# A change to a kernel

A Trainium2 kernel in raw Bass. Each change is traced through the code before it is run; then its result is given, and at the end why.

## The inputs

From the reference program:

~~~python
kernel_name = 'mk_dlrm_tower_d1_rec_r8_a15af1'
~~~

The reference program's inputs, by name, type and shape:

~~~text
r_dense_features: float32 [2048, 128]
ids: int32 [2048, 26]
tbl_0: float32 [1250, 128]
tbl_1: float32 [1000, 128]
tbl_2: float32 [1250, 128]
tbl_3: float32 [1000, 128]
tbl_4: float32 [12500, 128]
tbl_5: float32 [12500, 128]
tbl_6: float32 [12500, 128]
tbl_7: float32 [12500, 128]
tbl_8: float32 [125000, 128]
tbl_9: float32 [12500, 128]
tbl_10: float32 [1250, 128]
tbl_11: float32 [1000, 128]
tbl_12: float32 [12500, 128]
tbl_13: float32 [1250, 128]
tbl_14: float32 [1000, 128]
tbl_15: float32 [12500, 128]
tbl_16: float32 [12500, 128]
tbl_17: float32 [12500, 128]
tbl_18: float32 [1000, 128]
tbl_19: float32 [1000, 128]
tbl_20: float32 [1000, 128]
tbl_21: float32 [1000, 128]
tbl_22: float32 [1000, 128]
tbl_23: float32 [1000, 128]
tbl_24: float32 [1000, 128]
tbl_25: float32 [1000, 128]
W_top1: float32 [607, 512]
b_top1: float32 [512]
W_top2: float32 [512, 256]
b_top2: float32 [256]
W_top3: float32 [256, 1]
~~~

## The kernel

This version passes the check below.

~~~python
from contextlib import ExitStack
import concourse.bass as bass
from concourse import mybir
ALU = mybir.AluOpType
ACT = mybir.ActivationFunctionType
F32 = mybir.dt.float32
F32R = mybir.dt.float32r
I32 = mybir.dt.int32
P = 128
U = 2
BS = U * P
NOH = 8
S = 4
K = P // S
PAD = 32
OH_BUFS = 3
TB = 3
BANK = 512
def last_use(n, per_block, buffers):
    if n >= buffers:
        return per_block + n - buffers + 1
    before = [m for m in range(per_block) if m % buffers == n % buffers]
    return before[-1] + 1
def build_dlrm_tower(nc, dense, ids, ids_t, tables, w1, b1, w2, b2, w3, out):
    B, D = dense.shape
    F = len(tables)
    TG = F - NOH
    NB = B // BS
    VOH = tables[TG].shape[0]
    NCH = 8
    CR = VOH // NCH
    NG = TG + 1
    GROUPS = [(g, min(g + 4, NG)) for g in range(0, NG, 4)]
    OGROUPS = [(g, min(g + 2, NOH)) for g in range(0, NOH, 2)]
    NGR, NOG = len(GROUPS), len(OGROUPS)
    TILE_GROUPS = U * NGR
    TURNS = TILE_GROUPS + NOG
    TURN_ORDER = [(0, 0), (0, 1), ("oh", 0)] + [(0, g) for g in range(2, NGR)]
    TURN_ORDER += [("oh", g) for g in range(1, NOG)] + [(1, g) for g in range(NGR)]
    turn_use = {what: n for n, what in enumerate(TURN_ORDER)}
    TURNED_0 = NGR + NOG
    NPAIR = (F + 1) * F // 2
    PC = NPAIR // 3
    H1, H2 = w1.shape[1], w2.shape[1]
    N1, N2 = H1 // P, H2 // P
    SETS = BANK // PAD
    GB = K // SETS
    CPB = 4
    CGROUPS = [(c, min(c + CPB, F)) for c in range(0, F, CPB)]
    POSTS = len(CGROUPS) + 2
    assert D == P and NB * BS == B and CR * NCH == VOH and CR <= P and PC * 3 == NPAIR and PC <= P
    assert N1 * BS == NCH * D == 2 * H1 == N1 * H2
    assert all(t.shape[0] == VOH for t in tables[TG:])
    pair_at = [c * F - c * (c - 1) // 2 for c in range(F + 1)]
    with ExitStack() as ctx:
        def sb(name, shape, dt=F32):
            return ctx.enter_context(nc.sbuf_tensor(name, shape, dt))
        def psum(name):
            return ctx.enter_context(nc.psum_tensor(name, [P, BANK], F32))
        def sem(name):
            return ctx.enter_context(nc.semaphore(name))
        ones = sb("ones", [P, P])
        ident = sb("ident", [P, P])
        row_of = sb("row_of", [P, NCH], I32)
        idx = [sb(f"idx{u}", [P, F], I32) for u in range(U)]
        rows = [sb(f"rows{u}", [P, NG, D]) for u in range(U)]
        ids_bc = sb("ids_bc", [P, NOH, BS], I32)
        onehot = [sb(f"onehot{i}", [P, NCH, BS], F32R) for i in range(OH_BUFS)]
        raw = [sb(f"raw{i}", [P, N1 * BS]) for i in range(2)]
        h1 = raw[0][:].rearrange("p (n j) -> p n j", j=BS)
        tbl_raw = [raw[i][:].rearrange("p (c d) -> p c d", d=D) for i in range(2)]
        w_dense, w_dense2 = raw[0][:, 0:H1], raw[0][:, H1:2 * H1]
        w_pair_01 = raw[1][0:PC, :].rearrange("p (q n) -> p q n", n=H1)
        w_pair_2 = raw[0][0:PC, 0:H1]
        w2_raw = raw[1][:, 0:N1 * H2].rearrange("p (k n) -> p k n", n=H2)
        tbl_hi = [sb(f"tbl_hi{i}", [P, NCH, D], F32R) for i in range(NOH)]
        tbl_lo = [sb(f"tbl_lo{i}", [P, NCH, D], F32R) for i in range(NOH)]
        slot_flat = sb("slot_flat", [P, U, P * (F + 1) + PAD - F - 1])
        slot_t = slot_flat[:, :, 0:P * (F + 1)].rearrange("d u (j f) -> d u j f", f=F + 1)
        gram = sb("gram", [P, F, U * K])
        pairs = sb("pairs", [U * K, S, NPAIR])
        pairs_hi = sb("pairs_hi", [PC, 3, BS], F32R)
        pairs_lo = sb("pairs_lo", [PC, 3, BS], F32R)
        dense_hi = sb("dense_hi", [P, BS], F32R)
        dense_lo = sb("dense_lo", [P, BS], F32R)
        h1_hi = sb("h1_hi", [P, N1, BS], F32R)
        h1_lo = sb("h1_lo", [P, N1, BS], F32R)
        h2 = sb("h2", [P, N2, BS])
        y_row = sb("y_row", [1, BS])
        w_dense_hi = sb("w_dense_hi", [P, H1], F32R)
        w_dense_lo = sb("w_dense_lo", [P, H1], F32R)
        w_pair_hi = sb("w_pair_hi", [PC, 3, H1], F32R)
        w_pair_lo = sb("w_pair_lo", [PC, 3, H1], F32R)
        w2_hi = sb("w2_hi", [P, N1, H2], F32R)
        w2_lo = sb("w2_lo", [P, N1, H2], F32R)
        w3_sb = sb("w3_sb", [P, N2])
        b1_sb = sb("b1_sb", [P, N1])
        b2_sb = sb("b2_sb", [P, N2])
        turn_bank = [psum(f"turn_bank{i}") for i in range(TB)]
        gram_bank = psum("gram_bank")
        post_bank = [psum(f"post_bank{i}") for i in range(2)]
        mlp_bank = [psum(f"mlp_bank{i}") for i in range(2)]
        idx_landed = [sem(f"idx_landed{u}") for u in range(U)]
        dense_landed = [sem(f"dense_landed{u}") for u in range(U)]
        rows_landed = [[sem(f"rows_landed{u}_{g}") for g in range(NGR)] for u in range(U)]
        ids_bc_landed = sem("ids_bc_landed")
        tbl_landed = [sem(f"tbl_landed{i}") for i in range(2)]
        w1_landed = sem("w1_landed")
        w2_landed = sem("w2_landed")
        vectors_landed = sem("vectors_landed")
        out_stored = sem("out_stored")
        ones_made = sem("ones_made")
        consts_made = sem("consts_made")
        pads_made = sem("pads_made")
        w_dense_made = sem("w_dense_made")
        w_hi_made = sem("w_hi_made")
        w_lo_made = sem("w_lo_made")
        hi_made = sem("hi_made")
        lo_made = sem("lo_made")
        onehot_made = sem("onehot_made")
        turned = sem("turned")
        picked = sem("picked")
        turn_copied = sem("turn_copied")
        dense_hi_made = sem("dense_hi_made")
        dense_lo_made = sem("dense_lo_made")
        gram_made = sem("gram_made")
        gram_copied = sem("gram_copied")
        post_made = sem("post_made")
        post_copied = sem("post_copied")
        pairs_hi_made = sem("pairs_hi_made")
        l1_made = sem("l1_made")
        h1_made = sem("h1_made")
        h1_lo_made = sem("h1_lo_made")
        l2_made = sem("l2_made")
        h2_made = sem("h2_made")
        l3_made = sem("l3_made")
        y_made = sem("y_made")
        sp_passed = sem("sp_passed")
        pool_passed = sem("pool_passed")
        pe_passed = sem("pe_passed")
        block = ctx.enter_context(nc.Block())
        @block.sync
        def _(sp):
            def load_idx(b, u):
                sp.dma_start(idx[u][:], ids[bass.ds(b * BS + u * P, P), :]).then_inc(idx_landed[u], 16)
            def load_dense(b, u):
                sp.dma_start(rows[u][:, 0, :],
                             dense[bass.ds(b * BS + u * P, P), :]).then_inc(dense_landed[u], 16)
            def load_ids_bc(b):
                src = ids_t[TG:F, bass.ds(b * BS, BS)].partition_broadcast(P)
                sp.dma_start(ids_bc[:], src).then_inc(ids_bc_landed, 16)
            load_idx(0, 0)
            load_dense(0, 0)
            load_idx(0, 1)
            load_ids_bc(0)
            for i in range(NOH):
                if i >= 2:
                    sp.wait_ge(lo_made, i - 1)
                src = tables[TG + i].rearrange("(c p) d -> p c d", p=CR)
                sp.dma_start(tbl_raw[i % 2][0:CR], src).then_inc(tbl_landed[i % 2], 16)
            load_dense(0, 1)
            sp.dma_start(w3_sb[:], w3).then_inc(vectors_landed, 16)
            sp.dma_start(b1_sb[:], b1).then_inc(vectors_landed, 16)
            sp.dma_start(b2_sb[:], b2).then_inc(vectors_landed, 16)
            with sp.Fori(1, NB) as b:
                for u in range(U):
                    for g in range(NGR):
                        lo, hi = GROUPS[g]
                        sp.wait_ge(rows_landed[u][g], b * 16 * (hi - max(lo, 1)))
                        sp.sem_inc(sp_passed, 1)
                    load_idx(b, u)
                    sp.wait_ge(turned, (b - 1) * TILE_GROUPS + u * NGR + 1)
                    load_dense(b, u)
                    if u == 0:
                        sp.wait_ge(onehot_made, b * NOH)
                        load_ids_bc(b)
        @block.gpsimd
        def _(pool):
            nc.gpsimd.memset(ones[:], 1.0).then_inc(ones_made, 1)
            pool.wait_ge(ones_made, 1)
            nc.gpsimd.affine_select(out=ident[:], in_=ones[:], compare_op=ALU.is_equal, fill=0.0, base=0,
                                    pattern=[[-1, P]], channel_multiplier=1).then_inc(consts_made, 1)
            nc.gpsimd.iota(row_of[:], pattern=[[CR, NCH]], base=0, channel_multiplier=1).then_inc(consts_made, 1)
            def gather(b, first):
                for u in range(U):
                    pool.wait_ge(idx_landed[u], (b + 1) * 16)
                    for g, (lo, hi) in enumerate(GROUPS):
                        if not first:
                            pool.wait_ge(turned, (b - 1) * TILE_GROUPS + u * NGR + g + 1)
                            pool.sem_inc(pool_passed, 1)
                        for slot in range(max(lo, 1), hi):
                            t = slot - 1
                            nc.gpsimd.indirect_dma_start(
                                rows[u][:, slot, :], None, tables[t],
                                bass.IndirectOffsetOnAxis(ap=idx[u][:, t:t + 1], axis=0),
                            ).then_inc(rows_landed[u][g], 16)
            gather(0, True)
            with pool.Fori(1, NB) as b:
                gather(b, False)
        @block.tensor
        def _(pe):
            def turn_tile(b, u, first, groups=range(NGR)):
                for g in groups:
                    lo, hi = GROUPS[g]
                    n = turn_use[u, g]
                    if lo == 0:
                        pe.wait_ge(dense_landed[u], (b + 1) * 16)
                    pe.wait_ge(rows_landed[u][g], (b + 1) * 16 * (hi - max(lo, 1)))
                    if not first or n >= TB:
                        pe.wait_ge(turn_copied, (b - 1) * TURNS + last_use(n, TURNS, TB))
                    for slot in range(lo, hi):
                        j = slot - lo
                        mm = nc.tensor.transpose(turn_bank[n % TB][:, j * P:(j + 1) * P],
                                                 rows[u][:, slot, :], ident[:])
                    mm.then_inc(turned, 1)
            def pick(b, first, groups=range(NOG)):
                for g in groups:
                    lo, hi = OGROUPS[g]
                    n = turn_use["oh", g]
                    if not first or n >= TB:
                        pe.wait_ge(turn_copied, (b - 1) * TURNS + last_use(n, TURNS, TB))
                    for i in range(lo, hi):
                        pe.wait_ge(onehot_made, b * NOH + i + 1)
                        if first:
                            pe.wait_ge(lo_made, i + 1)
                        for c in range(NCH):
                            for part in (tbl_hi, tbl_lo):
                                mm = nc.tensor.matmul(
                                    turn_bank[n % TB][:, (i - lo) * BS:(i - lo + 1) * BS],
                                    part[i][0:CR, c, :], onehot[i % OH_BUFS][0:CR, c, :],
                                    start=(c == 0 and part is tbl_hi), stop=(c == NCH - 1 and part is tbl_lo))
                        mm.then_inc(picked, 1)
            def gram_tile(b, u, first, banks=range(GB)):
                pe.wait_ge(turn_copied, b * TURNS + (TURNS if u else TURNED_0))
                for h in banks:
                    if not first or u or h:
                        pe.wait_ge(gram_copied, (b * U + u) * GB + h)
                    for k in range(SETS):
                        for s in range(S):
                            at = s * K + h * SETS + k
                            mm = nc.tensor.matmul(gram_bank[s * PAD:(s + 1) * PAD, k * PAD:k * PAD + F],
                                                  slot_flat[:, u, at * (F + 1):at * (F + 1) + PAD],
                                                  slot_t[:, u, at, 0:F],
                                                  start=True, stop=True, tile_position=(0, s * PAD))
                    mm.then_inc(gram_made, 1)
            def turn_gram(b, first, groups=range(len(CGROUPS))):
                for n in groups:
                    lo, hi = CGROUPS[n]
                    if n == 0:
                        pe.wait_ge(gram_copied, (b + 1) * U * GB)
                    if not first or n >= 2:
                        pe.wait_ge(post_copied, (b - 1) * POSTS + last_use(n, POSTS, 2))
                        pe.sem_inc(pe_passed, 1)
                    for c in range(lo, hi):
                        mm = nc.tensor.transpose(post_bank[n % 2][0:U * K, (c - lo) * P:(c - lo + 1) * P],
                                                 gram[:, c, :], ident[:])
                    mm.then_inc(post_made, 1)
            def turn_pairs(b):
                pe.wait_ge(post_copied, b * POSTS + len(CGROUPS))
                pe.sem_inc(pe_passed, 1)
                for i, chunks in enumerate(((0, 1), (2,))):
                    n = len(CGROUPS) + i
                    for j, q in enumerate(chunks):
                        for s in range(S):
                            at = j * BS + s * U * K
                            mm = nc.tensor.transpose(post_bank[n % 2][0:PC, at:at + U * K],
                                                     pairs[:, s, q * PC:(q + 1) * PC], ident[0:U * K, 0:U * K])
                    mm.then_inc(post_made, 1)
            def split_product(dst, w_hi, w_lo, x_hi, x_lo, start, stop):
                nc.tensor.matmul(dst, w_hi, x_hi, start=start, stop=False)
                nc.tensor.matmul(dst, w_hi, x_lo, start=False, stop=False)
                return nc.tensor.matmul(dst, w_lo, x_hi, start=False, stop=stop)
            def layer1(b, first):
                if first:
                    pe.wait_ge(w_lo_made, 4)
                    pe.wait_ge(vectors_landed, 3 * 16)
                pe.wait_ge(dense_lo_made, b + 1)
                pe.wait_ge(post_copied, (b + 1) * POSTS)
                for n in range(N1):
                    if not first and n == 0:
                        pe.wait_ge(h2_made, b * N2)
                    if not first and n == 2:
                        pe.wait_ge(y_made, b)
                    dst = mlp_bank[n // 2][:, (n % 2) * BS:(n % 2 + 1) * BS]
                    at = slice(n * P, (n + 1) * P)
                    split_product(dst, w_dense_hi[:, at], w_dense_lo[:, at], dense_hi[:], dense_lo[:], True, False)
                    for q in range(3):
                        mm = split_product(dst, w_pair_hi[:, q, at], w_pair_lo[:, q, at],
                                           pairs_hi[:, q, :], pairs_lo[:, q, :], False, q == 2)
                    if n % 2:
                        mm.then_inc(l1_made, 1)
            def layer2(b, parts=range(N2)):
                for m in parts:
                    for k in range(N1):
                        if m == 0:
                            pe.wait_ge(h1_lo_made, b * N1 + max(k, 1) + 1)
                        at = slice(m * P, (m + 1) * P)
                        mm = split_product(mlp_bank[0][:, m * BS:(m + 1) * BS], w2_hi[:, k, at], w2_lo[:, k, at],
                                           h1_hi[:, k, :], h1_lo[:, k, :], k == 0, k == N1 - 1)
                if m == N2 - 1:
                    mm.then_inc(l2_made, 1)
            def layer3(b):
                for k in range(N2):
                    pe.wait_ge(h2_made, b * N2 + k + 1)
                    mm = nc.tensor.matmul(mlp_bank[1][0:1, 0:BS], w3_sb[:, k:k + 1], h2[:, k, :],
                                          start=(k == 0), stop=(k == N2 - 1))
                mm.then_inc(l3_made, 1)
            pe.wait_ge(consts_made, 1)
            turn_tile(0, 0, True, range(0, 2))
            pick(0, True, range(0, 1))
            turn_tile(0, 0, True, range(2, NGR))
            pick(0, True, range(1, NOG))
            pe.wait_ge(pads_made, 1)
            gram_tile(0, 0, True)
            turn_tile(0, 1, True)
            gram_tile(0, 1, True, range(0, 1))
            def body(b, second):
                turn_tile(b, 0, False, range(0, 2))
                pick(b, False, range(0, 1))
                gram_tile(b - 1, 1, second, range(1, GB))
                turn_tile(b, 0, False, range(2, NGR))
                turn_gram(b - 1, second, range(0, 5))
                pick(b, False, range(1, 2))
                turn_gram(b - 1, second, range(5, len(CGROUPS)))
                pick(b, False, range(2, NOG))
                turn_pairs(b - 1)
                gram_tile(b, 0, False, range(0, 1))
                layer1(b - 1, second)
                gram_tile(b, 0, False, range(1, GB))
                turn_tile(b, 1, False, range(0, 2))
                layer2(b - 1, range(0, 1))
                turn_tile(b, 1, False, range(2, 3))
                layer2(b - 1, range(1, N2))
                turn_tile(b, 1, False, range(3, NGR))
                layer3(b - 1)
                gram_tile(b, 1, False, range(0, 1))
            body(1, True)
            with pe.Fori(2, NB) as b:
                body(b, False)
            gram_tile(NB - 1, 1, False, range(1, GB))
            turn_gram(NB - 1, False)
            turn_pairs(NB - 1)
            layer1(NB - 1, False)
            layer2(NB - 1)
            layer3(NB - 1)
        @block.scalar
        def _(act):
            def copy_tile(b, u, first, groups=range(NGR)):
                if not first and 0 in groups:
                    act.wait_ge(gram_made, ((b - 1) * U + u + 1) * GB)
                    act.wait_ge(dense_lo_made, b)
                for g in groups:
                    lo, hi = GROUPS[g]
                    n = turn_use[u, g]
                    act.wait_ge(turned, b * TILE_GROUPS + u * NGR + g + 1)
                    src = turn_bank[n % TB][:, 0:(hi - lo) * P].rearrange("d (f j) -> d j f", j=P)
                    nc.scalar.copy(slot_t[:, u, :, lo:hi], src).then_inc(turn_copied, 1)
            def copy_picked(b, first, groups):
                if not first and 0 in groups:
                    act.wait_ge(gram_made, b * U * GB)
                for g in groups:
                    lo, hi = OGROUPS[g]
                    n = turn_use["oh", g]
                    act.wait_ge(picked, b * NOH + hi)
                    dst = slot_t[:, :, :, NG + lo:NG + hi]
                    src = turn_bank[n % TB][:, 0:(hi - lo) * BS].rearrange("d (f u j) -> d u j f", u=U, j=P)
                    nc.scalar.copy(dst, src).then_inc(turn_copied, 1)
            def copy_dense(b, first):
                act.wait_ge(turn_copied, b * TURNS + turn_use[1, 0] + 1)
                if not first:
                    act.wait_ge(l1_made, b * (N1 // 2))
                src = slot_t[:, :, :, 0].rearrange("d u (s k) -> d s u k", s=S)
                dst = dense_hi[:].rearrange("d (s u k) -> d s u k", s=S, u=U)
                nc.scalar.copy(dst, src).then_inc(dense_hi_made, 1)
            def relu1(b):
                for n in range(N1):
                    if n % 2 == 0:
                        act.wait_ge(l1_made, b * (N1 // 2) + n // 2 + 1)
                    src = mlp_bank[n // 2][:, (n % 2) * BS:(n % 2 + 1) * BS]
                    nc.scalar.activation(h1[:, n, :], src, ACT.Relu, bias=b1_sb[:, n:n + 1])
                    nc.scalar.activation(h1_hi[:, n, :], src, ACT.Relu, bias=b1_sb[:, n:n + 1]).then_inc(h1_made, 1)
            def relu2(b):
                act.wait_ge(l2_made, b + 1)
                for m in range(N2):
                    nc.scalar.activation(h2[:, m, :], mlp_bank[0][:, m * BS:(m + 1) * BS],
                                         ACT.Relu, bias=b2_sb[:, m:m + 1]).then_inc(h2_made, 1)
            def store_y(b, first):
                act.wait_ge(l3_made, b + 1)
                if not first:
                    act.wait_ge(out_stored, b * 16)
                src = mlp_bank[1][0:1, 0:BS].rearrange("o (s u k) -> o s u k", s=S, u=U)
                dst = y_row[:].rearrange("o (u s k) -> o s u k", s=S, u=U)
                nc.scalar.copy(dst, src).then_inc(y_made, 1)
                act.wait_ge(y_made, b + 1)
                act.dma_start(out[bass.ds(b * BS, BS), :].rearrange("j o -> o j"), y_row[:]).then_inc(out_stored, 16)
            for i in range(NOH):
                act.wait_ge(tbl_landed[i % 2], (i // 2 + 1) * 16)
                nc.scalar.copy(tbl_hi[i][0:CR], tbl_raw[i % 2][0:CR]).then_inc(hi_made, 1)
                if i == 2:
                    copy_tile(0, 0, True, range(0, 2))
                if i == 4:
                    copy_picked(0, True, range(0, 1))
            copy_tile(0, 0, True, range(2, NGR))
            copy_picked(0, True, range(1, NOG))
            act.wait_ge(lo_made, NOH)
            act.dma_start(w_dense, w1[0:D, :]).then_inc(w1_landed, 16)
            act.dma_start(w_dense2, w1[D + NPAIR:2 * D + NPAIR, :]).then_inc(w1_landed, 16)
            w1_pair = w1[D:D + NPAIR, :].rearrange("(c p) n -> p c n", p=PC)
            act.dma_start(w_pair_01, w1_pair[:, 0:2, :]).then_inc(w1_landed, 16)
            copy_tile(0, 1, True, range(0, 2))
            act.wait_ge(w_dense_made, 1)
            nc.scalar.copy(w_dense_hi[:], w_dense).then_inc(w_hi_made, 1)
            nc.scalar.copy(w_pair_hi[:, 0:2, :], w_pair_01).then_inc(w_hi_made, 1)
            act.wait_ge(w_lo_made, 1)
            act.dma_start(w_pair_2, w1_pair[:, 2, :]).then_inc(w1_landed, 16)
            act.wait_ge(w_lo_made, 2)
            act.dma_start(w2_raw, w2.rearrange("(k p) n -> p k n", p=P)).then_inc(w2_landed, 16)
            copy_tile(0, 1, True, range(2, NGR))
            copy_dense(0, True)
            act.wait_ge(w1_landed, 4 * 16)
            nc.scalar.copy(w_pair_hi[:, 2, :], w_pair_2).then_inc(w_hi_made, 1)
            act.wait_ge(w2_landed, 16)
            nc.scalar.copy(w2_hi[:], w2_raw).then_inc(w_hi_made, 1)
            def body(b, second):
                copy_tile(b, 0, False, range(0, 2))
                copy_picked(b, False, range(0, 1))
                copy_tile(b, 0, False, range(2, NGR))
                copy_picked(b, False, range(1, NOG))
                relu1(b - 1)
                copy_tile(b, 1, False, range(0, 3))
                relu2(b - 1)
                copy_tile(b, 1, False, range(3, NGR))
                store_y(b - 1, second)
                copy_dense(b, False)
            act.wait_ge(w_lo_made, 3)
            body(1, True)
            with act.Fori(2, NB) as b:
                body(b, False)
            relu1(NB - 1)
            relu2(NB - 1)
            store_y(NB - 1, False)
            act.wait_ge(out_stored, NB * 16)
        @block.vector
        def _(dve):
            def make_onehot(b, i, first):
                if i == 0:
                    dve.wait_ge(ids_bc_landed, (b + 1) * 16)
                if not first or i >= OH_BUFS:
                    dve.wait_ge(picked, (b - 1) * NOH + last_use(i, NOH, OH_BUFS))
                nc.vector.tensor_tensor(
                    onehot[i % OH_BUFS][0:CR], ids_bc[0:CR, i:i + 1, :].to_broadcast([CR, NCH, BS]),
                    row_of[0:CR, :].unsqueeze(2).to_broadcast([CR, NCH, BS]), ALU.is_equal,
                ).then_inc(onehot_made, 1)
            def copy_gram(b, u, h):
                dve.wait_ge(gram_made, (b * U + u) * GB + h + 1)
                src = gram_bank[:].rearrange("p (k c) -> p c k", c=PAD)[:, 0:F, :]
                at = u * K + h * SETS
                nc.vector.tensor_copy(gram[:, :, at:at + SETS], src).then_inc(gram_copied, 1)
            def pack_pairs(b, groups=range(len(CGROUPS))):
                for n in groups:
                    lo, hi = CGROUPS[n]
                    dve.wait_ge(post_made, b * POSTS + n + 1)
                    for c in range(lo, hi):
                        src = post_bank[n % 2][0:U * K, (c - lo) * P:(c - lo + 1) * P]
                        src = src.rearrange("p (s a) -> p s a", a=PAD)[:, :, c + 1:F + 1]
                        cp = nc.vector.tensor_copy(pairs[:, :, pair_at[c]:pair_at[c + 1]], src)
                    cp.then_inc(post_copied, 1)
            def split_pairs(b):
                for i, (lo, hi) in enumerate(((0, 2), (2, 3))):
                    n = len(CGROUPS) + i
                    dve.wait_ge(post_made, b * POSTS + n + 1)
                    src = post_bank[n % 2][0:PC, 0:(hi - lo) * BS].rearrange("p (q j) -> p q j", j=BS)
                    nc.vector.tensor_copy(pairs_hi[:, lo:hi, :], src).then_inc(pairs_hi_made, 1)
                    dve.wait_ge(pairs_hi_made, b * 2 + i + 1)
                    nc.vector.tensor_tensor(pairs_lo[:, lo:hi, :], src, pairs_hi[:, lo:hi, :].bitcast(F32),
                                            ALU.subtract).then_inc(post_copied, 1)
            def split_dense(b):
                dve.wait_ge(dense_hi_made, b + 1)
                nc.vector.tensor_tensor(
                    dense_lo[:].rearrange("d (s u k) -> d s u k", s=S, u=U),
                    slot_t[:, :, :, 0].rearrange("d u (s k) -> d s u k", s=S),
                    dense_hi[:].bitcast(F32).rearrange("d (s u k) -> d s u k", s=S, u=U),
                    ALU.subtract).then_inc(dense_lo_made, 1)
            def split_h1(b):
                for n in range(N1):
                    dve.wait_ge(h1_made, b * N1 + n + 1)
                    nc.vector.tensor_tensor(h1_lo[:, n, :], h1[:, n, :], h1_hi[:, n, :].bitcast(F32),
                                            ALU.subtract).then_inc(h1_lo_made, 1)
            nc.vector.memset(slot_flat[:, :, P * (F + 1):], 0.0).then_inc(pads_made, 1)
            dve.wait_ge(consts_made, 2)
            for i in range(NOH):
                dve.wait_ge(hi_made, i + 1)
                nc.vector.tensor_tensor(tbl_lo[i][0:CR], tbl_raw[i % 2][0:CR],
                                        tbl_hi[i][0:CR].bitcast(F32), ALU.subtract).then_inc(lo_made, 1)
                if i < OH_BUFS:
                    make_onehot(0, i, True)
            for i in range(OH_BUFS, NOH):
                make_onehot(0, i, True)
            def split_weight(i, lo, hi, whole):
                dve.wait_ge(w_hi_made, i + 1)
                nc.vector.tensor_tensor(lo, whole, hi.bitcast(F32), ALU.subtract).then_inc(w_lo_made, 1)
            copy_gram(0, 0, 0)
            dve.wait_ge(w1_landed, 3 * 16)
            nc.vector.tensor_tensor(w_dense, w_dense, w_dense2, ALU.add).then_inc(w_dense_made, 1)
            copy_gram(0, 0, 1)
            split_weight(0, w_dense_lo[:], w_dense_hi[:], w_dense)
            split_weight(1, w_pair_lo[:, 0:2, :], w_pair_hi[:, 0:2, :], w_pair_01)
            for i in range(OH_BUFS):
                make_onehot(1, i, False)
            split_dense(0)
            copy_gram(0, 1, 0)
            split_weight(2, w_pair_lo[:, 2, :], w_pair_hi[:, 2, :], w_pair_2)
            split_weight(3, w2_lo[:], w2_hi[:], w2_raw)
            def steps(b, last):
                make_onehot(b, OH_BUFS, False)
                copy_gram(b - 1, 1, 1)
                pack_pairs(b - 1, range(0, 4))
                make_onehot(b, OH_BUFS + 1, False)
                pack_pairs(b - 1, range(4, 5))
                for i in range(OH_BUFS + 2, min(OH_BUFS + 3, NOH)):
                    make_onehot(b, i, False)
                pack_pairs(b - 1, range(5, len(CGROUPS)))
                for i in range(OH_BUFS + 3, NOH):
                    make_onehot(b, i, False)
                split_pairs(b - 1)
                copy_gram(b, 0, 0)
                split_h1(b - 1)
                copy_gram(b, 0, 1)
                if not last:
                    for i in range(OH_BUFS):
                        make_onehot(b + 1, i, False)
                split_dense(b)
                copy_gram(b, 1, 0)
            with dve.Fori(1, NB - 1) as b:
                steps(b, False)
            steps(NB - 1, True)
            copy_gram(NB - 1, 1, 1)
            pack_pairs(NB - 1)
            split_pairs(NB - 1)
            split_h1(NB - 1)
def kernel(**inputs):
    import numpy as _np
    import concourse.bacc as _bacc
    from concourse import mybir as _mybir
    from concourse.bass_utils import run_bass_kernel_spmd as _run
    nc = _bacc.Bacc("TRN2", target_bir_lowering=False, num_devices=1)
    arrays = {}
    def given(name, array):
        a = _np.ascontiguousarray(array)
        arrays[f"in_{name}_dram"] = a
        return nc.dram_tensor(f"in_{name}_dram", a.shape, _mybir.dt.from_np(a.dtype), kind="ExternalInput").ap()
    dense = given("r_dense_features", inputs["r_dense_features"])
    ids = given("ids", inputs["ids"])
    ids_t = given("ids_t", _np.asarray(inputs["ids"]).T)
    tables = [given(f"tbl_{t}", inputs[f"tbl_{t}"]) for t in range(inputs["ids"].shape[1])]
    w1, w2 = given("W_top1", inputs["W_top1"]), given("W_top2", inputs["W_top2"])
    b1, b2, w3 = (given(n, _np.asarray(inputs[n]).reshape(-1, 128).T) for n in ("b_top1", "b_top2", "W_top3"))
    out = nc.dram_tensor("out_0_dram", (dense.shape[0], 1), _mybir.dt.float32, kind="ExternalOutput").ap()
    build_dlrm_tower(nc, dense, ids, ids_t, tables, w1, b1, w2, b2, w3, out)
    r = _run(nc, [arrays], core_ids=[0])
    return r.results[0]["out_0_dram"]
~~~

## The check

Each version is built for the chip and then run in the instruction-level simulator with its race detector on. The run must end, and the outputs must be finite and agree with the reference within bounds. A version can fail by a data race, a semaphore race, a deadlock, NaN or inf, wrong values, a read of memory that it has not written, or a refusal by the build. The simulator fills memory that was never written with NaN and refuses most reads of bytes that still belong to an earlier tile.

## Change 1, to the kernel above

~~~diff
--- before.py
+++ after.py
@@ -14,6 +14,7 @@
 K = P // S
 PAD = 32
 OH_BUFS = 3
+RAWS = 3
 TB = 3
 BANK = 512
 def last_use(n, per_block, buffers):
@@ -40,18 +41,19 @@
     turn_use = {what: n for n, what in enumerate(TURN_ORDER)}
     TURNED_0 = NGR + NOG
     NPAIR = (F + 1) * F // 2
-    PC = NPAIR // 3
+    pair_at = [c * F - c * (c - 1) // 2 for c in range(F + 1)]
+    CS = next(c for c in range(F) if NPAIR - pair_at[c] <= P)
+    FA, FB = pair_at[CS], NPAIR - pair_at[CS]
+    CHUNKS = [(0, FB), (FA, NPAIR), (FB, FA)]
     H1, H2 = w1.shape[1], w2.shape[1]
     N1, N2 = H1 // P, H2 // P
     SETS = BANK // PAD
     GB = K // SETS
-    CPB = 4
-    CGROUPS = [(c, min(c + CPB, F)) for c in range(0, F, CPB)]
-    POSTS = len(CGROUPS) + 2
-    assert D == P and NB * BS == B and CR * NCH == VOH and CR <= P and PC * 3 == NPAIR and PC <= P
+    JGROUPS = [(j, min(j + 4, F - CS)) for j in range(0, F - CS, 4)]
+    POSTS = len(JGROUPS) + 2
+    assert D == P and NB * BS == B and CR * NCH == VOH and CR <= P and CS <= F - CS and FA - FB <= FB
     assert N1 * BS == NCH * D == 2 * H1 == N1 * H2
     assert all(t.shape[0] == VOH for t in tables[TG:])
-    pair_at = [c * F - c * (c - 1) // 2 for c in range(F + 1)]
     with ExitStack() as ctx:
         def sb(name, shape, dt=F32):
             return ctx.enter_context(nc.sbuf_tensor(name, shape, dt))
@@ -68,19 +70,20 @@
         onehot = [sb(f"onehot{i}", [P, NCH, BS], F32R) for i in range(OH_BUFS)]
         raw = [sb(f"raw{i}", [P, N1 * BS]) for i in range(2)]
         h1 = raw[0][:].rearrange("p (n j) -> p n j", j=BS)
-        tbl_raw = [raw[i][:].rearrange("p (c d) -> p c d", d=D) for i in range(2)]
+        gram_flat = sb("gram", [P, (F - CS) * P])
+        gram = gram_flat[:].rearrange("p (j c i) -> p j c i", c=2, i=U * K)
+        tbl_raw = [x[:, 0:NCH * D].rearrange("p (c d) -> p c d", d=D) for x in (raw[0], raw[1], gram_flat)]
         w_dense, w_dense2 = raw[0][:, 0:H1], raw[0][:, H1:2 * H1]
-        w_pair_01 = raw[1][0:PC, :].rearrange("p (q n) -> p q n", n=H1)
-        w_pair_2 = raw[0][0:PC, 0:H1]
+        w_pair_01 = raw[1][0:FB, :].rearrange("p (q n) -> p q n", n=H1)
+        w_pair_2 = raw[0][0:FA - FB, 0:H1]
         w2_raw = raw[1][:, 0:N1 * H2].rearrange("p (k n) -> p k n", n=H2)
         tbl_hi = [sb(f"tbl_hi{i}", [P, NCH, D], F32R) for i in range(NOH)]
         tbl_lo = [sb(f"tbl_lo{i}", [P, NCH, D], F32R) for i in range(NOH)]
         slot_flat = sb("slot_flat", [P, U, P * (F + 1) + PAD - F - 1])
         slot_t = slot_flat[:, :, 0:P * (F + 1)].rearrange("d u (j f) -> d u j f", f=F + 1)
-        gram = sb("gram", [P, F, U * K])
-        pairs = sb("pairs", [U * K, S, NPAIR])
-        pairs_hi = sb("pairs_hi", [PC, 3, BS], F32R)
-        pairs_lo = sb("pairs_lo", [PC, 3, BS], F32R)
+        pairs = sb("pairs", [P, S, FA])
+        pairs_hi = sb("pairs_hi", [FB, 3, BS], F32R)
+        pairs_lo = sb("pairs_lo", [FB, 3, BS], F32R)
         dense_hi = sb("dense_hi", [P, BS], F32R)
         dense_lo = sb("dense_lo", [P, BS], F32R)
         h1_hi = sb("h1_hi", [P, N1, BS], F32R)
@@ -89,8 +92,8 @@
         y_row = sb("y_row", [1, BS])
         w_dense_hi = sb("w_dense_hi", [P, H1], F32R)
         w_dense_lo = sb("w_dense_lo", [P, H1], F32R)
-        w_pair_hi = sb("w_pair_hi", [PC, 3, H1], F32R)
-        w_pair_lo = sb("w_pair_lo", [PC, 3, H1], F32R)
+        w_pair_hi = sb("w_pair_hi", [FB, 3, H1], F32R)
+        w_pair_lo = sb("w_pair_lo", [FB, 3, H1], F32R)
         w2_hi = sb("w2_hi", [P, N1, H2], F32R)
         w2_lo = sb("w2_lo", [P, N1, H2], F32R)
         w3_sb = sb("w3_sb", [P, N2])
@@ -104,7 +107,7 @@
         dense_landed = [sem(f"dense_landed{u}") for u in range(U)]
         rows_landed = [[sem(f"rows_landed{u}_{g}") for g in range(NGR)] for u in range(U)]
         ids_bc_landed = sem("ids_bc_landed")
-        tbl_landed = [sem(f"tbl_landed{i}") for i in range(2)]
+        tbl_landed = [sem(f"tbl_landed{i}") for i in range(RAWS)]
         w1_landed = sem("w1_landed")
         w2_landed = sem("w2_landed")
         vectors_landed = sem("vectors_landed")
@@ -139,6 +142,9 @@
         pool_passed = sem("pool_passed")
         pe_passed = sem("pe_passed")
         block = ctx.enter_context(nc.Block())
+        def load_table(engine, i):
+            src = tables[TG + i].rearrange("(c p) d -> p c d", p=CR)
+            engine.dma_start(tbl_raw[i % RAWS][0:CR], src).then_inc(tbl_landed[i % RAWS], 16)
         @block.sync
         def _(sp):
             def load_idx(b, u):
@@ -150,14 +156,13 @@
                 src = ids_t[TG:F, bass.ds(b * BS, BS)].partition_broadcast(P)
                 sp.dma_start(ids_bc[:], src).then_inc(ids_bc_landed, 16)
             load_idx(0, 0)
+            load_ids_bc(0)
             load_dense(0, 0)
             load_idx(0, 1)
-            load_ids_bc(0)
-            for i in range(NOH):
-                if i >= 2:
-                    sp.wait_ge(lo_made, i - 1)
-                src = tables[TG + i].rearrange("(c p) d -> p c d", p=CR)
-                sp.dma_start(tbl_raw[i % 2][0:CR], src).then_inc(tbl_landed[i % 2], 16)
+            for i in range(2, NOH):
+                if i >= RAWS:
+                    sp.wait_ge(lo_made, i - RAWS + 1)
+                load_table(sp, i)
             load_dense(0, 1)
             sp.dma_start(w3_sb[:], w3).then_inc(vectors_landed, 16)
             sp.dma_start(b1_sb[:], b1).then_inc(vectors_landed, 16)
@@ -243,29 +248,31 @@
                                                   slot_t[:, u, at, 0:F],
                                                   start=True, stop=True, tile_position=(0, s * PAD))
                     mm.then_inc(gram_made, 1)
-            def turn_gram(b, first, groups=range(len(CGROUPS))):
+            def turn_gram(b, first, groups=range(len(JGROUPS))):
                 for n in groups:
-                    lo, hi = CGROUPS[n]
+                    lo, hi = JGROUPS[n]
                     if n == 0:
                         pe.wait_ge(gram_copied, (b + 1) * U * GB)
                     if not first or n >= 2:
                         pe.wait_ge(post_copied, (b - 1) * POSTS + last_use(n, POSTS, 2))
                         pe.sem_inc(pe_passed, 1)
-                    for c in range(lo, hi):
-                        mm = nc.tensor.transpose(post_bank[n % 2][0:U * K, (c - lo) * P:(c - lo + 1) * P],
-                                                 gram[:, c, :], ident[:])
+                    for j in range(lo, hi):
+                        mm = nc.tensor.transpose(post_bank[n % 2][:, (j - lo) * P:(j - lo + 1) * P],
+                                                 gram_flat[:, j * P:(j + 1) * P], ident[:])
                     mm.then_inc(post_made, 1)
             def turn_pairs(b):
-                pe.wait_ge(post_copied, b * POSTS + len(CGROUPS))
+                n = len(JGROUPS)
+                pe.wait_ge(post_copied, b * POSTS + n)
                 pe.sem_inc(pe_passed, 1)
-                for i, chunks in enumerate(((0, 1), (2,))):
-                    n = len(CGROUPS) + i
-                    for j, q in enumerate(chunks):
-                        for s in range(S):
-                            at = j * BS + s * U * K
-                            mm = nc.tensor.transpose(post_bank[n % 2][0:PC, at:at + U * K],
-                                                     pairs[:, s, q * PC:(q + 1) * PC], ident[0:U * K, 0:U * K])
-                    mm.then_inc(post_made, 1)
+                for s in range(S):
+                    mm = nc.tensor.transpose(post_bank[n % 2][0:FB, s * P:(s + 1) * P],
+                                             pairs[:, s, 0:FB], ident[:])
+                mm.then_inc(post_made, 1)
+                for s in range(S):
+                    at = s * U * K
+                    mm = nc.tensor.transpose(post_bank[(n + 1) % 2][0:FA - FB, at:at + U * K],
+                                             pairs[0:U * K, s, FB:FA], ident[0:U * K, 0:U * K])
+                mm.then_inc(post_made, 1)
             def split_product(dst, w_hi, w_lo, x_hi, x_lo, start, stop):
                 nc.tensor.matmul(dst, w_hi, x_hi, start=start, stop=False)
                 nc.tensor.matmul(dst, w_hi, x_lo, start=False, stop=False)
@@ -284,9 +291,9 @@
                     dst = mlp_bank[n // 2][:, (n % 2) * BS:(n % 2 + 1) * BS]
                     at = slice(n * P, (n + 1) * P)
                     split_product(dst, w_dense_hi[:, at], w_dense_lo[:, at], dense_hi[:], dense_lo[:], True, False)
-                    for q in range(3):
-                        mm = split_product(dst, w_pair_hi[:, q, at], w_pair_lo[:, q, at],
-                                           pairs_hi[:, q, :], pairs_lo[:, q, :], False, q == 2)
+                    for q, (lo, hi) in enumerate(CHUNKS):
+                        mm = split_product(dst, w_pair_hi[0:hi - lo, q, at], w_pair_lo[0:hi - lo, q, at],
+                                           pairs_hi[0:hi - lo, q, :], pairs_lo[0:hi - lo, q, :], False, q == 2)
                     if n % 2:
                         mm.then_inc(l1_made, 1)
             def layer2(b, parts=range(N2)):
@@ -319,9 +326,9 @@
                 pick(b, False, range(0, 1))
                 gram_tile(b - 1, 1, second, range(1, GB))
                 turn_tile(b, 0, False, range(2, NGR))
-                turn_gram(b - 1, second, range(0, 5))
+                turn_gram(b - 1, second, range(0, 2))
                 pick(b, False, range(1, 2))
-                turn_gram(b - 1, second, range(5, len(CGROUPS)))
+                turn_gram(b - 1, second, range(2, len(JGROUPS)))
                 pick(b, False, range(2, NOG))
                 turn_pairs(b - 1)
                 gram_tile(b, 0, False, range(0, 1))
@@ -393,32 +400,43 @@
                 nc.scalar.copy(dst, src).then_inc(y_made, 1)
                 act.wait_ge(y_made, b + 1)
                 act.dma_start(out[bass.ds(b * BS, BS), :].rearrange("j o -> o j"), y_row[:]).then_inc(out_stored, 16)
-            for i in range(NOH):
-                act.wait_ge(tbl_landed[i % 2], (i // 2 + 1) * 16)
-                nc.scalar.copy(tbl_hi[i][0:CR], tbl_raw[i % 2][0:CR]).then_inc(hi_made, 1)
-                if i == 2:
-                    copy_tile(0, 0, True, range(0, 2))
-                if i == 4:
-                    copy_picked(0, True, range(0, 1))
-            copy_tile(0, 0, True, range(2, NGR))
-            copy_picked(0, True, range(1, NOG))
+            load_table(act, 0)
+            load_table(act, 1)
+            def split_table(i):
+                act.wait_ge(tbl_landed[i % RAWS], (i // RAWS + 1) * 16)
+                nc.scalar.copy(tbl_hi[i][0:CR], tbl_raw[i % RAWS][0:CR]).then_inc(hi_made, 1)
+            split_table(0)
+            split_table(1)
+            split_table(2)
+            copy_tile(0, 0, True, range(0, 2))
+            split_table(3)
+            copy_picked(0, True, range(0, 1))
+            split_table(4)
+            for g in range(2, NGR):
+                copy_tile(0, 0, True, range(g, g + 1))
+                if g + 3 < NOH:
+                    split_table(g + 3)
+            for i in range(NGR + 3, NOH):
+                split_table(i)
+            copy_picked(0, True, range(1, NOG - 1))
             act.wait_ge(lo_made, NOH)
             act.dma_start(w_dense, w1[0:D, :]).then_inc(w1_landed, 16)
             act.dma_start(w_dense2, w1[D + NPAIR:2 * D + NPAIR, :]).then_inc(w1_landed, 16)
-            w1_pair = w1[D:D + NPAIR, :].rearrange("(c p) n -> p c n", p=PC)
-            act.dma_start(w_pair_01, w1_pair[:, 0:2, :]).then_inc(w1_landed, 16)
+            for q, (lo, hi) in enumerate(CHUNKS[0:2]):
+                act.dma_start(w_pair_01[:, q, :], w1[D + lo:D + hi, :]).then_inc(w1_landed, 16)
+            copy_picked(0, True, range(NOG - 1, NOG))
             copy_tile(0, 1, True, range(0, 2))
             act.wait_ge(w_dense_made, 1)
             nc.scalar.copy(w_dense_hi[:], w_dense).then_inc(w_hi_made, 1)
             nc.scalar.copy(w_pair_hi[:, 0:2, :], w_pair_01).then_inc(w_hi_made, 1)
             act.wait_ge(w_lo_made, 1)
-            act.dma_start(w_pair_2, w1_pair[:, 2, :]).then_inc(w1_landed, 16)
+            act.dma_start(w_pair_2, w1[D + CHUNKS[2][0]:D + CHUNKS[2][1], :]).then_inc(w1_landed, 16)
             act.wait_ge(w_lo_made, 2)
             act.dma_start(w2_raw, w2.rearrange("(k p) n -> p k n", p=P)).then_inc(w2_landed, 16)
             copy_tile(0, 1, True, range(2, NGR))
             copy_dense(0, True)
-            act.wait_ge(w1_landed, 4 * 16)
-            nc.scalar.copy(w_pair_hi[:, 2, :], w_pair_2).then_inc(w_hi_made, 1)
+            act.wait_ge(w1_landed, 5 * 16)
+            nc.scalar.copy(w_pair_hi[0:FA - FB, 2, :], w_pair_2).then_inc(w_hi_made, 1)
             act.wait_ge(w2_landed, 16)
             nc.scalar.copy(w2_hi[:], w2_raw).then_inc(w_hi_made, 1)
             def body(b, second):
@@ -453,27 +471,38 @@
                 ).then_inc(onehot_made, 1)
             def copy_gram(b, u, h):
                 dve.wait_ge(gram_made, (b * U + u) * GB + h + 1)
-                src = gram_bank[:].rearrange("p (k c) -> p c k", c=PAD)[:, 0:F, :]
-                at = u * K + h * SETS
-                nc.vector.tensor_copy(gram[:, :, at:at + SETS], src).then_inc(gram_copied, 1)
-            def pack_pairs(b, groups=range(len(CGROUPS))):
+                src = gram_bank[:].rearrange("p (k c) -> p c k", c=PAD)
+                at = slice(u * K + h * SETS, u * K + (h + 1) * SETS)
+                nc.vector.tensor_copy(gram[:, 0:CS, 0, at], src[:, 0:CS, :])
+                nc.vector.tensor_copy(gram[:, :, 1, at], src[:, CS:F, :]).then_inc(gram_copied, 1)
+            def pack_pairs(b, groups=range(len(JGROUPS))):
                 for n in groups:
-                    lo, hi = CGROUPS[n]
+                    lo, hi = JGROUPS[n]
                     dve.wait_ge(post_made, b * POSTS + n + 1)
-                    for c in range(lo, hi):
-                        src = post_bank[n % 2][0:U * K, (c - lo) * P:(c - lo + 1) * P]
-                        src = src.rearrange("p (s a) -> p s a", a=PAD)[:, :, c + 1:F + 1]
-                        cp = nc.vector.tensor_copy(pairs[:, :, pair_at[c]:pair_at[c + 1]], src)
+                    for j in range(lo, hi):
+                        for part, c in enumerate((j, CS + j)):
+                            if part == 0 and c >= CS:
+                                continue
+                            at = slice(part * U * K, (part + 1) * U * K)
+                            src = post_bank[n % 2][at, (j - lo) * P:(j - lo + 1) * P]
+                            src = src.rearrange("p (s a) -> p s a", a=PAD)[:, :, c + 1:F + 1]
+                            dst = pairs[at, :, pair_at[c] - part * FA:pair_at[c + 1] - part * FA]
+                            cp = nc.vector.tensor_copy(dst, src)
                     cp.then_inc(post_copied, 1)
             def split_pairs(b):
-                for i, (lo, hi) in enumerate(((0, 2), (2, 3))):
-                    n = len(CGROUPS) + i
+                for i in range(2):
+                    n = len(JGROUPS) + i
                     dve.wait_ge(post_made, b * POSTS + n + 1)
-                    src = post_bank[n % 2][0:PC, 0:(hi - lo) * BS].rearrange("p (q j) -> p q j", j=BS)
-                    nc.vector.tensor_copy(pairs_hi[:, lo:hi, :], src).then_inc(pairs_hi_made, 1)
+                    if i == 0:
+                        src = post_bank[n % 2][0:FB, :].rearrange("p (s c j) -> p c s j", s=S, c=2)
+                        hi, lo = (x[:, 0:2, :].rearrange("p c (s j) -> p c s j", s=S)
+                                  for x in (pairs_hi, pairs_lo))
+                    else:
+                        src = post_bank[n % 2][0:FA - FB, 0:BS]
+                        hi, lo = (x[0:FA - FB, 2, :] for x in (pairs_hi, pairs_lo))
+                    nc.vector.tensor_copy(hi, src).then_inc(pairs_hi_made, 1)
                     dve.wait_ge(pairs_hi_made, b * 2 + i + 1)
-                    nc.vector.tensor_tensor(pairs_lo[:, lo:hi, :], src, pairs_hi[:, lo:hi, :].bitcast(F32),
-                                            ALU.subtract).then_inc(post_copied, 1)
+                    nc.vector.tensor_tensor(lo, src, hi.bitcast(F32), ALU.subtract).then_inc(post_copied, 1)
             def split_dense(b):
                 dve.wait_ge(dense_hi_made, b + 1)
                 nc.vector.tensor_tensor(
@@ -487,20 +516,18 @@
                     nc.vector.tensor_tensor(h1_lo[:, n, :], h1[:, n, :], h1_hi[:, n, :].bitcast(F32),
                                             ALU.subtract).then_inc(h1_lo_made, 1)
             nc.vector.memset(slot_flat[:, :, P * (F + 1):], 0.0).then_inc(pads_made, 1)
+            nc.vector.memset(gram[:, CS:, 0, :], 0.0)
             dve.wait_ge(consts_made, 2)
             for i in range(NOH):
                 dve.wait_ge(hi_made, i + 1)
-                nc.vector.tensor_tensor(tbl_lo[i][0:CR], tbl_raw[i % 2][0:CR],
+                nc.vector.tensor_tensor(tbl_lo[i][0:CR], tbl_raw[i % RAWS][0:CR],
                                         tbl_hi[i][0:CR].bitcast(F32), ALU.subtract).then_inc(lo_made, 1)
-                if i < OH_BUFS:
-                    make_onehot(0, i, True)
-            for i in range(OH_BUFS, NOH):
                 make_onehot(0, i, True)
             def split_weight(i, lo, hi, whole):
                 dve.wait_ge(w_hi_made, i + 1)
                 nc.vector.tensor_tensor(lo, whole, hi.bitcast(F32), ALU.subtract).then_inc(w_lo_made, 1)
             copy_gram(0, 0, 0)
-            dve.wait_ge(w1_landed, 3 * 16)
+            dve.wait_ge(w1_landed, 4 * 16)
             nc.vector.tensor_tensor(w_dense, w_dense, w_dense2, ALU.add).then_inc(w_dense_made, 1)
             copy_gram(0, 0, 1)
             split_weight(0, w_dense_lo[:], w_dense_hi[:], w_dense)
@@ -509,19 +536,16 @@
                 make_onehot(1, i, False)
             split_dense(0)
             copy_gram(0, 1, 0)
-            split_weight(2, w_pair_lo[:, 2, :], w_pair_hi[:, 2, :], w_pair_2)
+            split_weight(2, w_pair_lo[0:FA - FB, 2, :], w_pair_hi[0:FA - FB, 2, :], w_pair_2)
             split_weight(3, w2_lo[:], w2_hi[:], w2_raw)
             def steps(b, last):
                 make_onehot(b, OH_BUFS, False)
+                make_onehot(b, OH_BUFS + 1, False)
                 copy_gram(b - 1, 1, 1)
-                pack_pairs(b - 1, range(0, 4))
-                make_onehot(b, OH_BUFS + 1, False)
-                pack_pairs(b - 1, range(4, 5))
-                for i in range(OH_BUFS + 2, min(OH_BUFS + 3, NOH)):
+                pack_pairs(b - 1, range(0, 2))
+                for i in range(OH_BUFS + 2, NOH):
                     make_onehot(b, i, False)
-                pack_pairs(b - 1, range(5, len(CGROUPS)))
-                for i in range(OH_BUFS + 3, NOH):
-                    make_onehot(b, i, False)
+                pack_pairs(b - 1, range(2, len(JGROUPS)))
                 split_pairs(b - 1)
                 copy_gram(b, 0, 0)
                 split_h1(b - 1)
~~~

### Trace

1. Hunks in order.
 - Constants: `RAWS = 3`; `PC` and `CGROUPS` go; `CS`, `FA`, `FB`, `CHUNKS` and `JGROUPS` arrive; `POSTS` changes.
 - Buffers: `gram_flat` replaces `gram` and also serves as `tbl_raw[2]`. `pairs` becomes `[P, S, FA]`. `pairs_hi/lo` and `w_pair_hi/lo` get FB rows.
 - `tbl_landed` becomes three semaphores. `load_table` is shared, with SP loading tables 2 and up and ACT loading 0 and 1.
 - PE: `turn_gram` transposes 128 columns at a time; `turn_pairs` and `layer1` use the new chunks; the `body` ranges change.
 - ACT: the prologue is reordered, and `w1_landed` now totals 5*16.
 - DVE: `copy_gram` is two copies, `pack_pairs` fills two partition halves, `split_pairs` is reshaped, a memset of `gram[:, CS:, 0, :]` is added, and `steps` is reordered.

2. Sizes. The number of tables is 26 (`tbl_0` to `tbl_25`). The old assertion `PC * 3 == NPAIR and PC <= P`, with ranges of 5 and more CGROUPS, fits F=26 (NPAIR 351, PC 117); F=26 is used below. The remainder after column c is n(n+1)/2 with n=26-c. n=16 gives 136 and n=15 gives 120, so CS=11, FA=231, FB=120 and FA-FB=111. The new assertion needs 11<=15 and 111<=120, and both hold. CHUNKS are (0,120), (231,351), (120,231). JGROUPS are (0,4), (4,8), (8,12), (12,15), so POSTS=6. TG=18, NG=19, NGR=5, NOG=4, TURNS=14.

3. Space. `gram` goes from 6656 to 7680 bytes per partition, and `pairs` from 5616 to 3696. The total falls by 896 bytes, so space closes. PSUM still has 3+1+2+2 = 8 banks.

4. Does the new memset clash with table 2, which SP loads at once? `tbl_raw[2]` is columns 0..1023 of `gram_flat`. The memset covers j=11..14, part 0, from column 11*128=1408. They are disjoint. The later `copy_gram` writes do overlap columns 0..1023. They wait on `gram_made`, which PE raises only after `pick` waited `lo_made` up to 8, hence after DVE and ACT finished with tables 2 and 5. Closed.

5. Are all `gram_flat` bytes written before PE transposes them? Part 0, j=0..10 comes from `gram[:, 0:CS, 0, at]`; part 1, j=0..14 from `gram[:, :, 1, at]`; part 0, j=11..14 from the memset. `at` takes 0..15, 16..31, 32..47, 48..63 over (u,h). PE waits `gram_copied >= (b+1)*4`. The first copy and the memset carry no increment, but they precede the increment on the same queue, and the Trainium skill's PSUM page calls the VectorE queue strict FIFO. Operand shapes are [128,11,16] and [128,15,16] on both sides. Every byte has a writer.

6. `turn_gram`: input [128,128], output all 128 partitions with (part, i) as rows and (s, a) as columns. Group of 4 fills 512 columns, one bank. Bank waits: n=2 needs `b*6+1`, n=3 needs `b*6+2`; n=0 needs `(b-1)*6+5`, n=1 `(b-1)*6+6`, which are the copies of turns 4 and 5 of the previous block. POSTS is even, and parity agrees. Closed.

7. `pack_pairs`: j=0 writes c=0 to `pairs[0:64, :, 0:26]` and c=11 to `pairs[64:128, :, 0:15]`. j=10 writes c=10 and c=21. j=14 skips part 0 (14>=11) and writes c=25, one column, at 119. Rows 0:64 are filled 0..230 and rows 64:128 are filled 0..119. Source and destination share partitions 0 or 64. `cp` is the last copy of each group.

8. `turn_pairs`: is the unwritten region `pairs[64:128, :, 120:231]` read? The first set reads `pairs[:, s, 0:FB]` and the second reads `pairs[0:U * K, s, FB:FA]`; neither touches it. Turn 4 goes to bank 0, 120 rows by 4*128 columns; turn 5 goes to bank 1, 111 rows by 256. The wait `post_copied >= b*6+4` frees both banks. DVE reads bank 0 after the first increment, while PE writes only bank 1, so no bank collision follows.

9. `split_pairs`: source columns (s, c, j) are viewed as c, s, j; the destination `pairs_hi[:, 0:2, :]` is viewed as c, s, j in 256 columns ordered (s,u,k), matching `dense_hi`. q=0 holds pairs 0..119, q=1 holds 231..350, q=2 holds 120..230: the CHUNKS order, and `w1[D + lo:D + hi, :]` is loaded in that order. Three free dims in `tensor_tensor` match s3s3d3. Input `src` is the single PSUM input. Rows 111..119 of q=2 stay unwritten, but `layer1` slices `0:hi - lo`, 111 rows. Write-after-read on `pairs_hi` by the next block is held by `post_made`, raised after the earlier `layer1` in PE order. Closed.

10. Weights. `w1_landed`: four DMAs give 64, and DVE waits 4*16. Can the fifth DMA help meet that wait? It is issued after `w_lo_made >= 1`, which DVE raises after its 64 wait. It cannot. ACT reads `w_pair_01` after `w_dense_made`, which is ordered behind 64. The last wait, 80, covers `w_pair_2`. Overwriting raw[0] and raw[1] follows `lo_made >= 8`.

11. Tables with two issuers of `tbl_landed[0]`: ACT's load 0, then SP's load 3. SP waits `lo_made >= 1`, which follows ACT's wait for 16 through `hi_made`. Load 4 waits 2, and load 7 waits 5. Load 5 waits 3, after the last use of table 2. No two increments of one semaphore are in flight together, and the waits are 16, 32, 48. Ordered.

12. Prologue deadlock? DVE now makes onehot(i) inside the table loop; i=3 needs `picked` 1, i=5 needs 3, i=7 needs 5. PE picks 0 and 1 need only lo and onehot 2. ACT: split 0-2, tiles 0-1, split 3 (load waits lo 1), copy of turn 2 (picked 2), split 4 (lo 2). Tile g=4 (n=5) needs `turn_copied` 3, already given. Split 5, 6, 7 need lo 3, 4, 5, and lo 5 follows onehot(3) only. PE then picks i=2, 3, reaching picked 4. i=4 needs lo 5, and i=5 needs hi 6 and picked 3. ACT copies turns 6 and 7 at picked 4 and 6, then waits lo 8, which follows onehot(6), needing picked 4. Turn 8 needs `turn_copied` 6. The copy order 0..8 matches TURN_ORDER. The next waits, `w_dense_made` and `w_lo_made`, follow `copy_gram(0,0,0)`, which needs only turns 0..8. No cycle.

13. Steady state at b: DVE makes onehots 3 and 4 (picked 8b+1, 8b+2, from pick group 0) before `copy_gram(b-1,1,1)`; PE runs that pick before `gram_tile(b-1,1)`. Packs 0-1 follow turns 0-1. Onehots 5, 6, 7 need picked 8b+3, +4, +5. The last comes from i=4 after turns 2-3, which need only packs 0-1, already done, and i=4 needs onehot 4, already made. `pick` of i=7 needs onehot 7, made before packs 2-3. `turn_pairs` then needs packs 2-3, which no longer wait on PE beyond turns 2-3. The first trip (second=True) skips only the n<2 wait, and the last block uses the defaults. No cycle.

14. Weighing: no fault was found. The riskiest new access is `gram_flat` doubling as `tbl_raw[2]`, closed by `pe.wait_ge(lo_made, i + 1)` ahead of every `gram_made`. The shared issuers of `tbl_landed` are closed by `sp.wait_ge(lo_made, i - RAWS + 1)`. The forecast is that it passes.

Verdict before the run: it passes the check (chance of passing: 88 in 100).

### Result

The version passed the check.

## Why change 1 passed

A near version was refused by the build:

~~~text
AssertionError: matmul: the stationary operand (lhsT) lowers to [[1664, 128], [704, 2], [1, 64]], which must be a [K, M] pattern with exactly one free dimension (got 3 dims including the partition dim); slice or rearrange lhsT so its free dims merge (the compiler back end: "RHS AP can only have one free dimension")
  line 205, in build_dlrm_tower: @block.tensor
  line 346, in _: body(1, True)
  line 331, in body: turn_gram(b - 1, second, range(0, 2))
  line 260, in turn_gram: mm = nc.tensor.transpose(post_bank[n % 2][:, (j - lo) * P:(j - lo + 1) * P],
~~~

From that version to this one (the hunks that bear on the fault; 3 others are left out):

~~~diff
--- before.py
+++ after.py
@@ -71,6 +71,6 @@
         raw = [sb(f"raw{i}", [P, N1 * BS]) for i in range(2)]
         h1 = raw[0][:].rearrange("p (n j) -> p n j", j=BS)
-        gram_flat = sb("gram", [P, F * U * K])
-        gram = gram_flat[:].rearrange("p (c j) -> p c j", j=U * K)
+        gram_flat = sb("gram", [P, (F - CS) * P])
+        gram = gram_flat[:].rearrange("p (j c i) -> p j c i", c=2, i=U * K)
         tbl_raw = [x[:, 0:NCH * D].rearrange("p (c d) -> p c d", d=D) for x in (raw[0], raw[1], gram_flat)]
         w_dense, w_dense2 = raw[0][:, 0:H1], raw[0][:, H1:2 * H1]
@@ -259,5 +259,5 @@
                     for j in range(lo, hi):
                         mm = nc.tensor.transpose(post_bank[n % 2][:, (j - lo) * P:(j - lo + 1) * P],
-                                                 gram[:, j:CS + j + 1:CS, :], ident[:])
+                                                 gram_flat[:, j * P:(j + 1) * P], ident[:])
                     mm.then_inc(post_made, 1)
             def turn_pairs(b):
@@ -473,7 +472,8 @@
             def copy_gram(b, u, h):
                 dve.wait_ge(gram_made, (b * U + u) * GB + h + 1)
-                src = gram_bank[:].rearrange("p (k c) -> p c k", c=PAD)[:, 0:F, :]
-                at = u * K + h * SETS
-                nc.vector.tensor_copy(gram[:, :, at:at + SETS], src).then_inc(gram_copied, 1)
+                src = gram_bank[:].rearrange("p (k c) -> p c k", c=PAD)
+                at = slice(u * K + h * SETS, u * K + (h + 1) * SETS)
+                nc.vector.tensor_copy(gram[:, 0:CS, 0, at], src[:, 0:CS, :])
+                nc.vector.tensor_copy(gram[:, :, 1, at], src[:, CS:F, :]).then_inc(gram_copied, 1)
             def pack_pairs(b, groups=range(len(JGROUPS))):
                 for n in groups:
@@ -517,4 +517,5 @@
                                             ALU.subtract).then_inc(h1_lo_made, 1)
             nc.vector.memset(slot_flat[:, :, P * (F + 1):], 0.0).then_inc(pads_made, 1)
+            nc.vector.memset(gram[:, CS:, 0, :], 0.0)
             dve.wait_ge(consts_made, 2)
             for i in range(NOH):
~~~

The riskiest place is the paired transpose. Each transpose of a JGROUPS step turns two 64-wide gram blocks, columns j and CS + j, in one instruction, so both must form one stationary operand.

The line that keeps it right is `gram_flat[:, j * P:(j + 1) * P]`: 128 adjacent columns, one free dimension. The near version used `gram[:, j:CS + j + 1:CS, :]` on a layout with columns in plain order. Its message shows the result, `[[1664, 128], [704, 2], [1, 64]]`: two blocks 704 elements apart, which cannot merge. 1664/64 gives F = 26 and 704/64 gives CS = 11. The one-free-dimension rule comes from the message; the Trainium skill's TensorE page says only that a transpose is a matmul with the data as one operand.

The fix moves the pairing into storage: `rearrange("p (j c i) -> p j c i", c=2, i=U * K)`, with `copy_gram` writing the two halves separately. Columns 0..10 have partners 11..21, while 22..25 stand alone, so part 0 of j = 11..14 has no data. `nc.vector.memset(gram[:, CS:, 0, :], 0.0)` fills it. Without that line the transposes would read unwritten bytes (not run). It starts at column 1408, clear of `tbl_raw[2]`, which ends at 1023.

On a chip. No chip run of this version is shown, and a pass in the simulator leaves that open.

The trace in hindsight. The forecast was right. Steps 4, 5 and 6 carry it: the memset stays clear of the table buffer, every `gram_flat` byte has a writer, and the bank waits recount. Step 6 gave the operand only as "input [128,128]" and did not test its free dimensions, the point on which the near version was refused.

Step 13 is false in "skips only the n<2 wait": with `second` true, `layer1` also skips its `h2_made` and `y_made` waits and adds `w_lo_made` 4 and `vectors_landed` 48, and `store_y` skips `out_stored`. The skipped waits would ask for 0 or less, and the added ones are met by prologue code whose only wait on a loop body is for `load_ids_bc(1)` in SP's first trip, which up to there needs only prologue work, so the step's conclusion stands.

Step 2 gave F = 26; the near version's 1664 confirms it.

To carry over. When two separate column blocks are merged into one TensorE transpose, check that the data operand lowers to one free dimension. If storage is reordered to make it so, check that every filler block is written before the first read.
